# A change to a kernel

A Trainium2 kernel in raw Bass. Each change is traced through the code before it is run; then its result is given, and at the end why.

## The inputs

From the reference program:

~~~python
kernel_name = 'mk_macaron_d1_jaxref_r8_0dd04a'
~~~

The reference program's inputs, by name, type and shape:

~~~text
L0_attn_x: float32 [1, 2048, 128]
L0_attn_in_w: float32 [128, 512]
L0_attn_conv_w: float32 [256, 1, 4]
L0_attn_conv_b: float32 [256]
L0_attn_x_proj_w: float32 [256, 96]
L0_attn_dt_w: float32 [64, 256]
L0_attn_dt_b: float32 [256]
L0_attn_A_log: float32 [256, 16]
L0_attn_D: float32 [256]
L0_attn_out_w: float32 [256, 128]
L0_attn_norm_w: float32 [128]
L0_ffn_Wqkv: float32 [6, 128, 3072]
L0_ffn_q_scale: float32 [6, 64]
L0_ffn_k_scale: float32 [6, 64]
L0_ffn_Wo: float32 [6, 1024, 128]
L0_ffn_ln_g: float32 [6, 128]
L0_ffn_ln_b: float32 [6, 128]
L0_ffn_W1: float32 [6, 128, 682]
L0_ffn_b1: float32 [6, 682]
L0_ffn_W2: float32 [6, 341, 128]
L0_ffn_b2: float32 [6, 128]
~~~

## The kernel

This version passes the check below. Parts that the changes do not touch are left out, as marked.

~~~python
import numpy as np
import concourse.bass as bass
from concourse import mybir
from contextlib import ExitStack
F32 = mybir.dt.float32
F32R = mybir.dt.float32r
BF16 = mybir.dt.bfloat16
ALU = mybir.AluOpType
ACT = mybir.ActivationFunctionType
AX = mybir.AxisListType
L = 2048
D = 128
NT = 16
NL = 6
N = NT * NL
RAMP = 28
H = 16
# ... lines 18 to 23 stand in the diff
NM = 45
def build(nc, xT, consts, wqk, wvo, w1, w2, lpar, qks, mpar, in_w, xp_w, dt_w, out_w, out):
    ctx = ExitStack()
    with ctx:
        def sb(name, shape, dt=F32):
            return ctx.enter_context(nc.sbuf_tensor(name, shape, dt))
# ... lines 30 to 43 stand in the diff
        MX = sb("MX", [128, 2, 16])
        SM = sb("SM", [128, 2, 16])
        RI = sb("RI", [128, 2, 16])
        WH, WL = sb("WH", [128, 4096], F32R), sb("WL", [128, 4096], F32R)
        XH, XL = sb("XH", [128, 1536], F32R), sb("XL", [128, 1536], F32R)
        W1H, W1L = sb("W1H", [128, 682], F32R), sb("W1L", [128, 682], F32R)
        XNH, XNL = sb("XNH", [128, 512], F32R), sb("XNL", [128, 512], F32R)
        ARENA = sb("ARENA", [128, 33762])
        VT1 = sb("VT1", [128, 2048])
        MD = nc.dram_tensor("MD", (NL, 128, 2048), F32, kind="Internal").ap()
        EB = sb("EB", [128, 3])
        eps, lnb, eps2 = EB[:, 0:1], EB[:, 1:2], EB[:, 2:3]
        PS = ctx.enter_context(nc.psum_tensor("PS", [128, 4, 1024], F32))
        PSB = PS[:, :, :].rearrange("p s (h n) -> p (s h) n", h=2)
        top = [0]
        def take(n):
            top[0] += n
            assert top[0] <= 33762, top[0]
            return ARENA[:, top[0] - n:top[0]]
        def heads(ap, n=H):
            return ap.rearrange("p (h d) -> p h d", h=n)
        def bc(ap, n):
            return ap.unsqueeze(2).broadcast_to([128, ap.shape[1], n])
        def by_pairs(ap):
            return ap.rearrange("p (h t) -> p h t", h=8)
        def by_halves(ap):
            return ap.rearrange("p (s j k) -> p s j k", s=2, j=H)
        def tables(act):
            return act.add_instruction(mybir.InstLoadActFuncSet(
                name=nc.get_next_instruction_name(), act_func_set_id=EXP_LN, ins=[], outs=[]))
        A, B = take(L + 1), take(L + 1)
# ... lines 75 to 89 left out
        QKR = take(1280)
# ... lines 91 to 101 left out
        assert top[0] <= 2 * (L + 1) + 6336
        top[0] = 2 * (L + 1) + 6336
        UC, RES, DL, DU = (take(2 * L).rearrange("p (c b t) -> p c b t", c=4, b=2) for _ in range(4))
        Y = DU
        ST = [take(1024).rearrange("p (b t) -> p b t", b=2) for _ in range(3)]
        BC = [take(1024) for _ in range(3)]
        CS = take(32)
        MW = take(256 + 256 + 256)
        DTW, OTW, DG = MW[0:65, 0:256], MW[:, 256:512], MW[:, 512:768]
        top[0] = 28354
        INW, SQX = take(512), take(1536)
        top[0] = 15554
        XCM = take(L)
        HR, SEL = WH[:, 0:L], WL[:, 0:32]
        NA = MP[:, M_AL:M_AL + 32]
        PSF = PS[:, :, :].rearrange("p s n -> p (s n)")
        SXT, RST, XCT = SQ[:, 0:512], SQ[:, 512:1024], T2[:, 0:512]
        def unit_tiles(u):
            return range(4 * u, 4 * u + 4) if u < UNITS - 2 else range(2 * u + N - 2 * UNITS, 2 * u + N - 2 * UNITS + 2)
        def unit(u):
            if u < UNITS - 2:
                return 512 * (u % 4), 512, slice(0, 512)
            o = 256 * (u - UNITS + 2)
            return 1536 + o, 256, slice(o, o + 256)
        const0_in, tab_in, const_in, out_put = (sem(n) for n in ("const0_in", "tab_in", "const_in", "out_put"))
        x_in = [sem(f"x_in{c}") for c in range(4)]
        ws_in = [sem(f"ws_in{g}") for g in range(2)]
        vo_in, mv_done, mv_ev, mv_put, mv_in, qk_in = (sem(n) for n in (
            "vo_in", "mv_done", "mv_ev", "mv_put", "mv_in", "qk_in"))
# ... lines 131 to 138 stand in the diff
        w_hi, w_lo = ([sem(f"{n}{g}") for g in ("q", "k", "va", "vb")] for n in ("w_hi", "w_lo"))
        q_done, k_done, va_done, vb_done = sem("q_done"), sem("k_done"), sem("va_done"), sem("vb_done")
        q_sq, k_sq, q_rot, k_rot, q_add, k_add, q_ss, k_ss = (sem(a + b) for b in (
            "_sq", "_rot", "_add", "_ss") for a in "qk")
        ss_max, ss_ln, rn_done, q_nrm, k_nrm, va_ev, vb_ev = (sem(n) for n in (
            "ss_max", "ss_ln", "rn_done", "q_nrm", "k_nrm", "va_ev", "vb_ev"))
        qT_done, kT_done, PT_done = (sem(n + "_done") for n in ("qT", "kT", "PT"))
        qT_ev, kT_ev, PT_ev, o_ev = (sem(n + "_ev") for n in ("qT", "kT", "PT", "o"))
        car_done, car_ev = sem("car_done"), sem("car_ev")
        S_done, mx_done, sub_done, exp_done, sm_done, ri_done = (sem(n + "_done") for n in (
            "S", "mx", "sub", "exp", "sm", "ri"))
        p_nrm, pv_done, oT_done, res_done = (sem(n) for n in ("p_nrm", "pv_done", "oT_done", "res_done"))
        f_mu, f_sq, f_var, f_ln, f_rs, f_xm, f_hi, f_lo, f_y, f_done = (
            sem("f_" + n) for n in ("mu", "sq", "var", "ln", "rs", "xm", "hi", "lo", "y", "done"))
        b_mul, b_add = sem("b_mul"), sem("b_add")
        f_hg, f_gelu, f_h = ([sem(f"f_{n}{j}") for j in range(3)] for n in ("hg", "gelu", "h"))
        w2_half, b2_half, x_half = sem("w2_half"), sem("b2_half"), sem("x_half")
        m_sel, m_na, m_neg, m_one = (sem("m_" + n) for n in ("sel", "na", "neg", "one"))
        m_mu, m_xc, m_sq, m_var, m_lnh, m_lnr, m_rh, m_rs, m_hb, m_xn, m_xs = (sem("m_" + n) for n in (
            "mu", "xc", "sq", "var", "lnh", "lnr", "rh", "rs", "hb", "xn", "xs"))
        m_u, m_g, m_c0, m_cv, m_uc, m_re, m_xp, m_xd, m_xh, m_xl = (sem("m_" + n) for n in (
            "u", "g", "c0", "cv", "uc", "re", "xp", "xd", "xh", "xl"))
        m_dt, m_min, m_ex, m_sp, m_dl, m_du, m_dw = (sem("m_" + n) for n in (
            "dt", "min", "ex", "sp", "dl", "du", "dw"))
        m_bc, m_bev, m_cs, m_pr, m_dg, m_y, m_yd, m_out, m_done = (sem("m_" + n) for n in (
            "bc", "bev", "cs", "pr", "dg", "y", "yd", "out", "done"))
        m_da, m_db, m_sc = ([sem(f"m_{n}{b}") for b in range(2)] for n in ("da", "db", "sc"))
        def mean_in(pe, r, c):
            if r == 0:
# ... lines 168 to 179 left out
        def tensor_stack(pe, r):
            n0, c0, l0 = N * r, UNITS * r, NL * r
            def after_tile(eng, sem, n):
                if n >= 0:
                    eng.wait_ge(sem, n0 + min(n, N - 1) + 1)
            def after_chunk(eng, sem, c):
                if c >= 0:
                    eng.wait_ge(sem, c0 + min(c, N // 4 - 1) + 1)
# ... lines 188 to 199 left out
            def q_project(n):
# ... lines 201 to 217 left out
                pe.wait_ge(w_lo[0], l0 + n // NT + 1)
# ... lines 219 to 223 left out
            def k_project(n):
# ... lines 225 to 234 left out
                pe.wait_ge(w_lo[1], l0 + n // NT + 1)
# ... lines 236 to 244 left out
            def v_project_high(n):
# ... lines 246 to 248 left out
                pe.wait_ge(w_lo[3], l0 + n // NT + 1)
                after_tile(pe, sub_done, n - 1)
                project(n, 3, 3, vb_done)
            def v_project_low(n):
# ... lines 253 to 255 left out
                pe.wait_ge(w_lo[2], l0 + n // NT + 1)
# ... lines 257 to 282 left out
            def transposes(slot, src, done):
                for j in range(8):
                    last = nc.tensor.transpose(PS[:, slot, 128 * j:128 * j + 128], src[:, 128 * j:128 * j + 128], ident)
                last.then_inc(done, 1)
            def q_transpose(n):
                if not 0 <= n < N:
                    return
                pe.wait_ge(q_nrm, n0 + n + 1)
                if n == 0:
                    pe.wait_ge(car_ev, n0 + 1)
                after_tile(pe, PT_ev, n - 2)
                if n == 1:
                    pe.wait_ge(va_ev, n0 + 1)
                transposes(2, QN[n % 2], qT_done)
            def k_transpose(n):
                if not 0 <= n < N:
                    return
                pe.wait_ge(k_nrm, n0 + n + 1)
                if n == 0:
                    pe.wait_ge(k_rot, n0 + 2)
                if n == 1:
                    pe.wait_ge(vb_ev, n0 + 1)
                if r == 0 and n % NT == 2:
                    pe.wait_ge(b_add, n // NT + 1)
                after_tile(pe, o_ev, n - 2)
                if n % 4 == 2:
                    after_chunk(pe, res_done, (n - 3) // 4)
                if n % 4 == 3:
                    after_chunk(pe, f_xm, (n - 4) // 4)
                if n % 4 == 0:
# ... lines 313 to 319 stand in the diff
                    pe.wait_ge(pad_set, r + 1)
                    pe.wait_ge(i_done, 4 * r + 3)
                    if r == 0:
                        pe.wait_ge(mv_ev, 2)
                    nc.tensor.matmul(PSB[:, 5, 0:256], conv_m, prev[:, :, 128:160], start=True, stop=True).then_inc(car_done, 1)
                    return
                pe.wait_ge(kT_ev, n0 + n)
                after_chunk(pe, f_h[2], (n - 5) // 4)
                nc.tensor.matmul(PSB[:, 2, 0:256], conv_m, prev[:, :, 128:160], start=True, stop=True).then_inc(car_done, 1)
            def score_tiles(n, pairs, slot=3):
                q, kt = heads(QT[n % 2], 8), by_pairs(KT[n % 2])
                for hp in pairs:
                    for win in range(4):
                        for par in range(2):
                            a, b, c = 64 * par, 64 * par + 64, 512 * par + 64 * hp
                            last = nc.tensor.matmul(
                                PS[32 * win:32 * win + 32, slot, c:c + 64], q[a:b, hp, 32 * win:32 * win + 32],
                                kt[a:b, hp, 32 * win:32 * win + 64], start=False, stop=True, skip_group_check=True)
                return last
            def score_masks(n, slot=3):
                for win in range(4):
                    pick = 32 * (n % NT == 0 and win == 0)
                    for par in range(2):
                        a, b = 64 * par, 64 * par + 64
                        nc.tensor.matmul(
                            PS[32 * win:32 * win + 32, slot, 512 * par:512 * par + 512], MK[a:b, pick:pick + 32],
                            MK[a:b, 64:128].unsqueeze(1).broadcast_to([64, 8, 64]), start=True, stop=False,
                            skip_group_check=True)
            def scores(n):
# ... lines 349 to 352 left out
                pe.wait_ge(car_ev, n0 + n + 1)
                if n == 0:
                    pe.wait_ge(i_done, 4 * r + 4)
                    if r == 0:
                        pe.wait_ge(masks_set, 1)
# ... lines 358 to 365 left out
                if n == 0:
                    pe.wait_ge(w_lo[3], l0 + 1)
# ... lines 368 to 383 left out
            def values(n):
# ... lines 385 to 388 left out
                if n % 4 == 2:
                    pe.wait_ge(car_ev, n0 + n + 3)
# ... lines 391 to 404 left out
            def centre_product(u, bank):
                q0, w, o = unit(u)
                nc.tensor.matmul(PSB[:, bank, 0:w], centre, B[:, q0:q0 + w], start=True, stop=True).then_inc(f_mu, 1)
# ... lines 408 to 448 left out
            def ffn_up0(x):
# ... lines 450 to 453 left out
                pe.wait_ge(w1_lo, l0 + c // 4 + 1)
                pe.wait_ge(qT_ev, n0 + x + 5)
                up_products(c, 0, 2 * 2)
            def ffn_up1(x):
# ... lines 458 to 461 left out
                pe.wait_ge(w1_lo, l0 + c // 4 + 1)
                pe.wait_ge(vb_ev, n0 + x + 5)
                up_products(c, 1, 2 * 3)
            def ffn_up2(x):
# ... lines 466 to 469 left out
                pe.wait_ge(w1_lo, l0 + c // 4 + 1)
                pe.wait_ge(kT_ev, n0 + x + 5)
                up_products(c, 2, 2 * 1)
            def down_products(u, bank):
                q0, w, x = unit(u)
                if u >= UNITS - 2:
                    pe.wait_ge(x_half, 5 * r + u - 4 * (NL - 1) + 1)
# ... lines 477 to 484 left out
            def ffn_down(x):
# ... lines 486 to 492 left out
                if c // 4 == NL - 1:
                    pe.wait_ge(w2_half, r + 1)
                down_products(c, 3)
            def finish_tiles():
                def tile(sem, n):
                    pe.wait_ge(sem, n0 + n + 1)
                def units(sem, u):
                    pe.wait_ge(sem, c0 + u + 1)
# ... lines 501 to 515 left out
                tile(car_ev, 95)
# ... lines 517 to 654 left out
        def tensor_mamba(pe):
# ... lines 656 to 705 left out
            def spread(k):
# ... lines 707 to 714 left out
                for j in range(2):
                    one = SEL[64:128, n + 16 * j:n + 16 * j + 1].broadcast_to([64, 128])
# ... lines 717 to 752 left out
        def scalar_stack(act, r):
            n0, c0, l0 = N * r, UNITS * r, NL * r
# ... lines 755 to 759 left out
            def rsqrt_in(c):
# ... lines 761 to 765 left out
                act.activation(RSI[c], RSI[c], ACT.Exp, scale=-0.5).then_inc(i_rs, 1)
            def high_input(k):
# ... lines 768 to 777 left out
                act.activation(XH[:, x], A[:, q0:q0 + 512], ACT.Copy).then_inc(x_hi, 1)
# ... lines 779 to 781 left out
            def high_weights(l, g):
                s = slice(1024 * g, 1024 * g + 1024)
                if g < 2:
                    act.wait_ge(ws_in[g], 16 * (l0 + l + 1))
                    if l:
                        act.wait_ge((q_done, k_done)[g], n0 + NT * l)
                    act.activation(WH[:, s], WS[:, s], ACT.Copy).then_inc(w_hi[g], 1)
# ... lines 789 to 796 left out
                act.activation(WH[:, s], MS[:, 1024 * (g - 2):1024 * (g - 2) + 1024], ACT.Copy).then_inc(w_hi[g], 1)
            def keep_merged(n):
# ... lines 799 to 804 left out
                act.activation(MS[:, 1024 * t:1024 * t + 1024], PS[:, 3, :], ACT.Copy).then_inc(mv_ev, 1)
            def keep_first(t):
                act.wait_ge(mv_done, t + 1)
                act.activation(MS[:, 1024 * t:1024 * t + 1024], PS[:, 3 - t, :], ACT.Copy).then_inc(mv_ev, 1)
# ... lines 809 to 811 left out
            def split_v_high(x):
                if 0 <= x < N - NT and x % NT == NT - 1:
                    if r == 0 and x // NT + 1 == NL - 1:
                        act.wait_ge(mv_put, 16 * NL)
# ... lines 816 to 822 left out
            def split_up(l):
                act.wait_ge(w1_in, 16 * (l0 + l + 1))
# ... lines 825 to 829 left out
                act.activation(W1H[:, :], W1, ACT.Copy, scale=LP[:, l * NP + P_G:l * NP + P_G + 1]).then_inc(w1_hi, 1)
# ... lines 831 to 852 left out
            def inverse_norms(n):
# ... lines 854 to 856 left out
                act.activation(SL[:, n % 2, :], SS[:, n % 2, :], ACT.Ln, scale=65536.0).then_inc(ss_ln, 1)
# ... lines 858 to 861 left out
                act.activation(RN[:, n % 2, :], SL[:, n % 2, :], ACT.Exp, scale=-0.5, bias=lnb).then_inc(rn_done, 1)
            def v_evacuate_low(n, slot=2):
# ... lines 864 to 868 left out
                act.activation(VT[n % 2][:, 0:1024], PS[:, slot, :], ACT.Copy).then_inc(va_ev, 1)
                if n == 0:
                    v_evacuate_high(0, 1)
            def v_evacuate_high(n, slot=3):
                if not 0 <= n < N or n == 0 and slot == 3:
                    return
                act.wait_ge(vb_done, n0 + n + 1)
                if n >= 2:
                    act.wait_ge(v_in[n % 2], 256 * ((n0 + n) // 2))
                act.activation(VT[n % 2][:, 1024:2048], PS[:, slot, :], ACT.Copy).then_inc(vb_ev, 1)
            def q_evacuate(n, slot=2):
                if not 0 <= n < N:
                    return
                act.wait_ge(qT_done, n0 + n + 1)
                if n >= 2:
                    act.wait_ge(S_done, n0 + n - 1)
                act.activation(QT[n % 2], PS[:, slot, :], ACT.Copy).then_inc(qT_ev, 1)
            def k_evacuate(n, slot=1):
                if not 0 <= n < N:
                    return
                act.wait_ge(kT_done, n0 + n + 1)
                if n >= 2:
                    act.wait_ge(S_done, n0 + n - 1)
                if n >= 1:
                    act.wait_ge(car_ev, n0 + n)
                act.activation(by_pairs(KT[n % 2])[:, :, 32:160], by_pairs(PS[:, slot, :]), ACT.Copy).then_inc(kT_ev, 1)
            def carry_evacuate(n):
                if not 0 <= n < N:
                    return
# ... lines 898 to 906 stand in the diff
            def exponentials(n):
                if not 0 <= n < N:
                    return
                act.wait_ge(sub_done, n0 + n + 1)
                if n >= 1:
                    act.wait_ge(PT_done, n0 + n)
                else:
                    act.wait_ge(q_add, n0 + 2)
                act.activation(by_halves(P), SB.rearrange("p (j s k) -> p s j k", j=H, s=2), ACT.Exp,
                               scale=8.0).then_inc(exp_done, 1)
            def p_evacuate(n, slot=2):
                if not 0 <= n < N:
                    return
                act.wait_ge(PT_done, n0 + n + 1)
                if n >= 1:
                    act.wait_ge(pv_done, n0 + n)
                act.activation(PTS, PS[:, slot, :], ACT.Copy).then_inc(PT_ev, 1)
            def o_evacuate(n, bank=2):
                if not 0 <= n < N:
                    return
                act.wait_ge(pv_done, n0 + n + 1)
                if n >= 4:
                    act.wait_ge(oT_done, c0 + n // 4)
                act.activation(OT4[:, 128 * (n % 4):128 * (n % 4) + 128], PSB[:, bank, 0:128], ACT.Copy).then_inc(o_ev, 1)
            def square(u, bank):
                q0, w, x = unit(u)
                act.wait_ge(f_mu, c0 + u + 1)
                if u >= UNITS - 2:
                    act.wait_ge(k_ss, n0 + N)
# ... lines 936 to 942 left out
            def inverse_root(u, bank):
# ... lines 944 to 948 left out
                act.activation(rs, rs, ACT.Exp, scale=-0.5).then_inc(f_rs, 1)
# ... lines 950 to 952 left out
            def high_part(u):
# ... lines 954 to 959 left out
                act.activation(XNH[:, x], xc, ACT.Copy).then_inc(f_hi, 1)
# ... lines 961 to 963 left out
            def gelu(u, j, bank):
                fn, (q0, w, x) = CH[j][1], unit(u)
                l = min(u // 4, NL - 1)
# ... lines 967 to 969 left out
                if r == 0 and u % 4 == 0 and u // 4 < NL:
# ... lines 971 to 991 left out
            if r == 0:
                act.wait_ge(eps_set, 1)
# ... lines 994 to 1086 left out
            if r == 0:
# ... lines 1088 to 1090 left out
                act.activation(MRH[:, 0:1536], MRH[:, 0:1536], ACT.Exp, scale=-0.5).then_inc(m_rh, 1)
                act.activation(NA, NA, ACT.Exp).then_inc(m_na, 1)
                for a in (64, 96):
                    last = act.activation(SEL[a:a + 32, :], ident[a:a + 32, a:a + 32], ACT.Copy)
                last.then_inc(m_sel, 1)
        def norm_logs(act, c, bank):
            s = slice(512 * c, 512 * c + 512)
            act.wait_ge(m_var, c + 1)
            act.activation(MRH[:, s], PSB[:, bank, :], ACT.Ln, bias=eps2, scale=1.0 + 1e-5).then_inc(m_lnh, 1)
            act.activation(MRS[:, s], PSB[:, bank, :], ACT.Ln, bias=eps).then_inc(m_lnr, 1)
        def scalar_mamba(act):
            chunks = [slice(512 * c, 512 * c + 512) for c in range(4)]
            def first_taps(c):
                for b in (1, 0):
                    act.wait_ge(m_u, 2 * c + 2 - b)
                    act.activation(UC[:, c, b, :], PSB[:, 4 * b + c, :], ACT.Identity,
                                   scale=MP[:, M_CW + 4 * b + 3:M_CW + 4 * b + 4],
# ... lines 1108 to 1113 left out
            act.activation(MRH[:, chunks[3]], MRH[:, chunks[3]], ACT.Exp, scale=-0.5).then_inc(m_rh, 1)
            first_taps(1)
            act.wait_ge(m_lnr, 3)
            act.activation(MRS[:, 0:1536], MRS[:, 0:1536], ACT.Exp, scale=-0.5).then_inc(m_rs, 1)
            first_taps(2)
            act.wait_ge(m_lnr, 4)
            act.activation(MRS[:, chunks[3]], MRS[:, chunks[3]], ACT.Exp, scale=-0.5).then_inc(m_rs, 1)
            first_taps(3)
            def keep_high(c):
                act.wait_ge(m_xp, c + 1)
                act.activation(HR[64:96, chunks[c]], PSB[64:96, 4 + c, :], ACT.Copy).then_inc(m_xh, 1)
# ... lines 1125 to 1143 left out
            def evacuate(k):
# ... lines 1145 to 1150 left out
                act.activation(BC[k % 3], PSF[:, 1024 * (k % 2):1024 * (k % 2) + 1024], ACT.Copy).then_inc(m_bev, 1)
            def keep_state(k):
                if k < 48:
# ... lines 1154 to 1157 left out
                    act.activation(CS[:, 2 * n:2 * n + 2], ST[k % 3][:, :, 511], ACT.Copy).then_inc(m_cs, 1)
            def decay(k, b):
# ... lines 1160 to 1162 left out
                act.activation(PSB[:, 4 + b, :], DL[:, h, b, :], ACT.Exp,
                               scale=NA[:, 16 * b + n:16 * b + n + 1]).then_inc(m_da[b], 1)
# ... lines 1165 to 1167 left out
            for k in range(64):
                decay(k, 0)
                if k:
                    keep_state(k - 1)
                decay(k, 1)
                if k < 63:
                    evacuate(k + 1)
        def layer_tables(l, g):
            scale = QKR[:, (l - 1) * 256:l * 256] if l else QKS[:, :]
            nc.vector.tensor_tensor(
                TAB[:, g, :, :], tab0[:, 256 * g:256 * g + 256].rearrange("p (a b) -> p a b", a=4),
                scale.rearrange("p (a b) -> p a b", a=4), ALU.mult).then_inc(tab_set, 1)
        def vector_stack(dve, r):
            n0, c0, l0 = N * r, UNITS * r, NL * r
            def scale_in(c):
                q0, rs = 512 * c, RSI[c]
                dve.wait_ge(i_rs, 4 * r + c + 1)
                nc.vector.tensor_tensor(A[0:64, q0:q0 + 512], PS[0:64, c, 0:512], rs[0:64, :], ALU.mult)
                nc.vector.tensor_tensor(A[64:128, q0 + 1:q0 + 513], PS[64:128, c, 0:512], rs[64:128, :],
                                        ALU.mult).then_inc(i_done, 1)
            def w1_low(l):
                dve.wait_ge(w1_hi, l0 + l + 1)
                nc.vector.scalar_tensor_tensor(W1L[:, :], W1, LP[:, l * NP + P_G:l * NP + P_G + 1], W1H[:, :].bitcast(F32),
                                               ALU.mult, ALU.subtract).then_inc(w1_lo, 1)
            def fold_bias(n):
                if r == 1 or not 0 <= n < N or n % NT != 1:
                    return
                l = n // NT
                par = LP[:, l * NP + P_BA:l * NP + P_BA + 6].rearrange("p (h j) -> p h j", h=2)
                add = PSB[:, 3, 0:6].rearrange("p (h j) -> p h j", h=2)
                dve.wait_ge(b_mul, l + 1)
                nc.vector.tensor_tensor(par[:, :, 0:2], par[:, :, 0:2], add[:, :, 0:2], ALU.add)
                nc.vector.tensor_tensor(par[0:85, :, 2], par[0:85, :, 2], add[0:85, :, 2], ALU.add).then_inc(b_add, 1)
            def first_low(g):
                s = slice(1024 * g, 1024 * g + 1024)
                dve.wait_ge(w_hi[g], l0 + 1)
                nc.vector.tensor_tensor(WL[:, s], MS[:, 1024 * (g - 2):1024 * (g - 2) + 1024], WH[:, s].bitcast(F32),
                                        ALU.subtract).then_inc(w_lo[g], 1)
# ... lines 1206 to 1217 stand in the diff
            def q_rotate2(n):
                if not 0 <= n < N:
                    return
                if n > 1:
                    dve.wait_ge(k_add, n0 + n)
                elif n == 0:
                    dve.wait_ge(i_done, 4 * r + 3)
                nc.vector.tensor_tensor(halves(P if n == 1 else T2), halves(PS[:, 0, :])[:, :, ::-1, :], table(n, 1),
                                        ALU.mult).then_inc(q_rot, 1)
            def k_rotate1(n):
                if not 0 <= n < N:
                    return
                dve.wait_ge(k_sq, n0 + n + 1)
                if n >= 2:
                    dve.wait_ge(kT_done, n0 + n - 1)
                nc.vector.tensor_tensor(halves(KN[n % 2]), halves(PS[:, 0 if n > 1 else 1, :]), table(n, 2), ALU.mult)
            def k_rotate2(n):
                if not 0 <= n < N:
                    return
                if n == 1:
                    dve.wait_ge(k_add, n0 + 1)
                else:
# ... lines 1240 to 1249 stand in the diff
                if n == 0 and r == 1:
                    mamba_residual(dve, 3, 7)
                dve.wait_ge(q_sq, n0 + n + 1)
                if n >= 2:
                    dve.wait_ge(ss_ln, n0 + n - 1)
                nc.vector.tensor_reduce(SS[:, n % 2, 0:16], heads(SQ), AX.X, ALU.add).then_inc(q_ss, 1)
            def k_sums(n):
                if not 0 <= n < N:
                    return
                dve.wait_ge(k_sq, n0 + n + 1)
                nc.vector.tensor_reduce(SS[:, n % 2, 16:32], heads(SQ if n > 1 else SB), AX.X, ALU.add).then_inc(k_ss, 1)
            def floor_sums(n):
                if not 0 <= n < N:
                    return
                dve.wait_ge(k_ss, n0 + n + 1)
                nc.vector.tensor_scalar_max(SS[:, n % 2, :], SS[:, n % 2, :], 1e-24).then_inc(ss_max, 1)
            def row_max(n, slot=3):
                if not 0 <= n < N:
                    return
                dve.wait_ge(S_done, n0 + n + 1)
                nc.vector.tensor_reduce(MX[:, n % 2, :], heads(PS[:, slot, :]), AX.X, ALU.max).then_inc(mx_done, 1)
            def subtract_max(n, slot=3):
                if not 0 <= n < N:
                    return
                dve.wait_ge(mx_done, n0 + n + 1)
                if n >= 1:
                    dve.wait_ge(exp_done, n0 + n)
                nc.vector.tensor_tensor(heads(SB), heads(PS[:, slot, :]), bc(MX[:, n % 2, :], 64),
                                        ALU.subtract).then_inc(sub_done, 1)
# ... lines 1279 to 1287 left out
            def unit_residual(u, bank):
                q0, w, x = unit(u)
                dve.wait_ge(oT_done, c0 + u + 1)
                nc.vector.tensor_tensor(B[0:64, q0:q0 + w], PSB[0:64, bank, 0:w], A[0:64, q0:q0 + w], ALU.add)
                nc.vector.tensor_tensor(B[64:128, q0 + 1:q0 + w + 1], PSB[64:128, bank, 0:w], A[64:128, q0 + 1:q0 + w + 1],
# ... lines 1293 to 1305 left out
            def half_input(u):
                q0, w, x = unit(u)
                k = u - 4 * (NL - 1)
                dve.wait_ge(res_done, c0 + u + 1)
                nc.vector.scalar_tensor_tensor(X[0:64, q0:q0 + w], B[0:64, q0:q0 + w], 0.5, X[0:64, q0:q0 + w],
                                               ALU.mult, ALU.add)
                nc.vector.scalar_tensor_tensor(X[64:128, q0:q0 + w], B[64:128, q0 + 1:q0 + w + 1], 0.5,
                                               X[64:128, q0:q0 + w], ALU.mult, ALU.add).then_inc(x_half, 1)
            def ffn_normalise(x):
                if 0 <= x < N and x % 4 == 3:
                    normalise(x // 4, 3)
                    if x // NT == NL - 1:
                        half_input(x // 4)
            def gate(u, j, bank):
                fn, (q0, w, x) = CH[j][1], unit(u)
                l = min(u // 4, NL - 1)
# ... lines 1322 to 1338 left out
            def half_output(u, bank):
                q0, w, x = unit(u)
                b2 = LP[:, (NL - 1) * NP + P_B2:(NL - 1) * NP + P_B2 + 1]
                dve.wait_ge(f_y, c0 + u + 1)
                dve.wait_ge(b2_half, 1)
                dve.wait_ge(x_half, 5 * r + u - 4 * (NL - 1) + 1)
# ... lines 1345 to 1348 left out
                                               X[0:64, q0:q0 + w], ALU.add, ALU.add)
                nc.vector.scalar_tensor_tensor(X[64:128, q0:q0 + w], PSB[64:128, bank, 0:w], b2[64:128, :],
                                               X[64:128, q0:q0 + w], ALU.add, ALU.add).then_inc(f_done, 1)
            def ffn_residual(x):
                if not 0 <= x < N or x % 4 != 3:
                    return
                c = x // 4
                l, q0 = c // 4, 512 * (c % 4)
                if l == NL - 1:
                    half_output(c, 3)
                    return
                par = LP[:, l * NP:(l + 1) * NP]
                dve.wait_ge(f_y, c0 + c + 1)
                nc.vector.scalar_tensor_tensor(A[0:64, q0:q0 + 512], PSB[0:64, 3, :], par[0:64, P_B2:P_B2 + 1],
                                               B[0:64, q0:q0 + 512], ALU.add, ALU.add)
                nc.vector.scalar_tensor_tensor(A[64:128, q0 + 1:q0 + 513], PSB[64:128, 3, :],
                                               par[64:128, P_B2:P_B2 + 1], B[64:128, q0 + 1:q0 + 513],
                                               ALU.add, ALU.add).then_inc(f_done, 1)
                if c % 4 == 3:
                    w1_low(l + 1)
                    if l + 1 == NL - 1:
                        dve.wait_ge(w2_in[1], 16 * (3 * r + 3))
                        nc.vector.tensor_scalar(W2[1], W2[1], 0.5, None, ALU.mult, ALU.bypass).then_inc(w2_half, 1)
            nc.vector.memset(A[64:128, 0:1], 0.0)
            scale_in(0)
            if r == 0:
                dve.wait_ge(tab_in, 32)
                for g in range(4):
                    layer_tables(0, g)
# ... lines 1378 to 1387 stand in the diff
                    if r == 0:
# ... lines 1389 to 1394 stand in the diff
                k_rotate2(s - 19)
                k_sums(s - 19)
                row_sums(s - 21)
                floor_sums(s - 19)
                if s == 18 + 2:
                    first_low(2)
                    first_low(3)
                gate0(s - 24)
                gate1(s - 24)
                gate2(s - 24)
                q_rotate1(s - 18)
                q_rotate2(s - 18)
                q_sums(s - 18)
                fold_bias(s - 20)
                ffn_residual(s - 24)
                row_max(s - 20)
                ffn_normalise(s - 23)
                subtract_max(s - 20)
                k_rotate1(s - 18)
            u = UNITS - 3
            k_rotate2(95)
            k_sums(95)
            floor_sums(95)
            residual(91)
            row_sums(93)
            row_max(94)
            subtract_max(94)
            normalise(u, 3)
            half_input(u)
# ... lines 1424 to 1457 left out
        def vector_mamba(dve):
# ... lines 1459 to 1502 left out
            for g in range(4):
                layer_tables(0, g)
# ... lines 1505 to 1526 left out
            def drive(k):
# ... lines 1528 to 1537 left out
                if k % 4 == 3:
                    dve.wait_ge(m_sc[1], k - 1)
                    nc.vector.tensor_tensor(DB[k % 2], DU[:, k // 16, :, :],
                                            PSB[:, 2 * (k % 2):2 * (k % 2) + 1, :].broadcast_to([128, 2, 512]),
# ... lines 1542 to 1584 left out
        def pool_stack(pool, r):
            n0, c0, l0 = N * r, UNITS * r, NL * r
# ... lines 1587 to 1593 left out
            def low_weights(l, g):
                s = slice(1024 * g, 1024 * g + 1024)
                src = WS[:, s] if g < 2 else MS[:, 1024 * (g - 2):1024 * (g - 2) + 1024]
                pool.wait_ge(w_hi[g], l0 + l + 1)
# ... lines 1598 to 1634 left out
            def p_normalise(n):
# ... lines 1636 to 1638 left out
                nc.gpsimd.tensor_tensor(
                    by_halves(P), by_halves(P), RI[:, n % 2, :].unsqueeze(1).unsqueeze(3).broadcast_to([128, 2, H, 32]),
# ... lines 1641 to 1648 left out
            if r == 0:
                nc.gpsimd.memset(V3[2], 0.0)
                nc.gpsimd.memset(KT[1], 0.0).then_inc(pad_set, 1)
# ... lines 1652 to 1654 left out
            if r == 1:
# ... lines 1656 to 1658 left out
                nc.gpsimd.memset(KT[1], 0.0).then_inc(pad_set, 1)
# ... lines 1660 to 1694 left out
        def pool_mamba(pool):
# ... lines 1696 to 1720 left out
            def read_out(k):
# ... lines 1722 to 1725 left out
                c = BC[k % 3][:, 512:1024].unsqueeze(1).broadcast_to([128, 2, 512])
# ... lines 1727 to 1732 left out
        def sync_stack(sp, r):
            n0, c0, l0 = N * r, UNITS * r, NL * r
# ... lines 1735 to 1741 left out
                sp.dma_start(W1, w1[l]).then_inc(w1_in, 16)
            def put_merged(l):
                sp.wait_ge(mv_ev, 2 * l + 2)
                sp.dma_start(MD[l], MS).then_inc(mv_put, 16)
            def load_merged(l):
                sp.dma_start(MS, MD[l]).then_inc(mv_in, 16)
            def spread(n, a):
                p, c = slice(32 * a, 32 * a + 32), slice(512 * a, 512 * a + 512)
                for j in range(4):
                    dst = V4[n % 2][p, 512 * j:512 * j + 512] if j < 3 else V3[n % 3][p, :]
                    sp.dma_start(dst, VT[n % 2][32 * j:32 * j + 32, c]).then_inc(v_in[n % 2], 16)
            def spread_values(n):
                if n == 0 and r == 0:
                    sp.wait_ge(mv_done, 2)
                if n >= 2:
                    sp.wait_ge(pv_done, n0 + n - 1)
                sp.wait_ge(vb_ev, n0 + n + 1)
                for a in (2, 3):
                    spread(n, a)
                sp.wait_ge(va_ev, n0 + n + 1)
                for a in (0, 1):
                    spread(n, a)
            if r == 1:
                load_projection(0)
                sp.wait_ge(mv_put, 16 * NL)
                load_merged(0)
            else:
                sp.dma_start(WS[:, 0:1024], wqk[0, :, 0:1024]).then_inc(ws_in[0], 16)
                sp.dma_start(C[:, 512:1664], consts[:, 512:1664]).then_inc(tab_in, 16)
# ... lines 1771 to 1776 stand in the diff
            for l in range(2):
                load_down(l)
            if r == 1:
                sp.wait_ge(m_out, 4)
            sp.dma_start(QKR, qks[:, 256:NL * 256]).then_inc(qk_in, 16)
            for n in range(N):
                spread_values(n)
                l, T = divmod(n, NT)
                if r == 0 and n == 0:
                    put_merged(0)
                if l + 1 < NL and T == 2:
                    for g in range(2):
                        sp.wait_ge(w_lo[g], l0 + l + 1)
                    if r == 0:
                        sp.dma_start(WS, wvo[l + 1]).then_inc(vo_in, 16)
                    else:
                        load_projection(l + 1)
                        for g in range(2, 4):
                            sp.wait_ge(w_lo[g], l0 + l + 1)
                        load_merged(l + 1)
                if l + 1 < NL and T == 10 and r == 0:
                    sp.wait_ge(mv_done, 2 * l + 4)
                    load_projection(l + 1)
                    put_merged(l + 1)
                if l + 1 < NL and T == 12:
                    sp.wait_ge(w1_lo, l0 + l + 1)
                    if r == 0:
                        sp.wait_ge(b_add, l + 1)
                    load_up(l + 1)
                if 1 <= l < NL - 1 and T == 13:
# ... lines 1807 to 1810 left out
        def _(sp):
            sp.dma_start(C[:, 0:512], consts[:, 0:512]).then_inc(const0_in, 16)
# ... lines 1813 to 1830 left out
        def _(act):
            scalar_stack(act, 0)
            act.wait_ge(f_done, UNITS)
            scalar_mamba(act)
            scalar_stack(act, 1)
        @block.tensor
        def _(pe):
            tensor_stack(pe, 0)
            pe.wait_ge(f_done, UNITS)
            tensor_mamba(pe)
            tensor_stack(pe, 1)
        @block.vector
        def _(dve):
            vector_stack(dve, 0)
            dve.wait_ge(f_done, UNITS)
            vector_mamba(dve)
            vector_stack(dve, 1)
        @block.gpsimd
        def _(pool):
            nc.gpsimd.memset(eps, 1e-5)
            nc.gpsimd.memset(eps2, 1e-10)
            nc.gpsimd.memset(lnb, float(8 * np.log(2.0))).then_inc(eps_set, 1)
            pool_stack(pool, 0)
            pool.wait_ge(f_done, UNITS)
            pool_mamba(pool)
            pool_stack(pool, 1)
def shape_constants():
    half = np.arange(0, 64, 2, dtype=np.float32)
    inv = (np.float32(1.0) / np.float32(10000.0) ** (half / np.float32(64))).astype(np.float64)
# ... lines 1860 to 1873 stand in the diff
            m[a, a] = m[b, b] = c[d] * g[d]
            m[b, a] = s[d] * g[d]
            m[a, b] = -s[d] * g[d]
    i, j = np.arange(32)[:, None], np.arange(64)[None, :]
    ok = (i <= j) & (j <= i + 32)
    pick = np.zeros((64, 64))
    pick[np.arange(64), np.arange(64)] = 1
# ... lines 1881 to 1887 stand in the diff
    a = {k: np.asarray(v) for k, v in inputs.items()}
    f = {k[len("L0_ffn_"):]: v for k, v in a.items() if k.startswith("L0_ffn_")}
    m = {k[len("L0_attn_"):]: v for k, v in a.items() if k.startswith("L0_attn_")}
    consts = shape_constants()
    wq = f["Wqkv"]
    wqk = wq[:, :, :2048]
    wv = wq[:, :, 2048:].reshape(NL, 128, 8, 2, 64).transpose(0, 3, 2, 4, 1)
    wo = f["Wo"].reshape(NL, 8, 2, 64, 128).transpose(0, 2, 1, 3, 4)
    wvo = np.stack([w.reshape(NL, 4, 2, 2, 64, 128).transpose(0, 3, 4, 2, 1, 5) for w in (wv, wo)], 3).reshape(NL, 128, 2048)
    w2 = np.zeros((NL, 384, 128), wq.dtype)
    w2[:, :341] = f["W2"]
    w2 = w2.reshape(NL, 3, 128, 128).transpose(0, 2, 1, 3).reshape(NL, 128, 384)
    lpar = np.zeros((128, NL, NP), wq.dtype)
    lpar[:, :, P_G], lpar[:, :, P_B], lpar[:, :, P_B2] = f["ln_g"].T, f["ln_b"].T, f["b2"].T
    for j, (f0, fn) in enumerate(CH):
        lpar[:fn, :, P_BA + j] = f["b1"][:, f0:f0 + fn].T
        lpar[:fn, :, P_BG + j] = f["b1"][:, 341 + f0:341 + f0 + fn].T
    swap = np.r_[32:64, 0:32]
    qs, ks = f["q_scale"], f["k_scale"]
    qks = np.stack([qs, qs[:, swap], ks, ks[:, swap]], 1).reshape(1, NL * 256)
    qks = np.ascontiguousarray(np.broadcast_to(qks, (128, NL * 256)))
    mpar = np.zeros((128, NM), wq.dtype)
    mpar[:, M_NW] = m["norm_w"]
    for b in range(2):
        s = slice(128 * b, 128 * b + 128)
        mpar[:, M_CB + b], mpar[:, M_D + b] = m["conv_b"][s], m["D"][s]
        mpar[:, M_CW + 4 * b:M_CW + 4 * b + 4] = m["conv_w"][s, 0]
        mpar[:, M_AL + 16 * b:M_AL + 16 * b + 16] = m["A_log"][s]
    def halves(w):
        return w.reshape(2, 128, -1).transpose(1, 0, 2).reshape(128, -1)
    arrays = {
        "xT": m["x"][0].T, "consts": consts, "wqk": wqk, "wvo": wvo, "w1": f["W1"], "w2": w2,
        "lpar": lpar.reshape(128, NL * NP), "qks": qks, "mpar": mpar, "in_w": m["in_w"],
        "xp_w": halves(m["x_proj_w"]), "dt_w": np.concatenate([m["dt_w"], m["dt_b"][None]], 0), "out_w": halves(m["out_w"]),
# ... lines 1922 to 1924 left out
    for k in list(arrays):
        v = np.ascontiguousarray(arrays.pop(k))
# ... lines 1927 to 1931 left out
    return np.ascontiguousarray(r.results[0]["out_0"].T).reshape(1, L, D)
~~~

## The check

Each version is built for the chip and then run in the instruction-level simulator with its race detector on. The run must end, and the outputs must be finite and agree with the reference within bounds. A version can fail by a data race, a semaphore race, a deadlock, NaN or inf, wrong values, a read of memory that it has not written, or a refusal by the build. The simulator fills memory that was never written with NaN and refuses most reads of bytes that still belong to an earlier tile.

## Change 1, to the kernel above

~~~diff
--- before.py
+++ after.py
@@ -18,6 +18,7 @@
 UNITS = N // 4 + 1
 CH = [(0, 128), (128, 128), (256, 85)]
 EXP_LN = 6
+TG = 8
 P_G, P_B, P_B2, P_BA, P_BG = 0, 1, 2, 3, 6
 NP = 9
 M_NW, M_CB, M_D, M_CW, M_AL = 0, 1, 3, 5, 13
@@ -30,14 +31,14 @@
         def sem(name):
             return ctx.enter_context(nc.semaphore("s_" + name))
         X = sb("X", [128, L])
-        C = sb("C", [128, 512 + 1024 + 128])
+        C = sb("C", [128, 512 + 2048 + 128 + 1])
         ident, onesd, centre, conv_m = (C[:, 128 * i:128 * i + 128] for i in range(4))
-        tab0 = C[:, 512:1536]
+        tab0, fall = C[:, 640:2688], C[:, 2688:2689]
         MK = sb("MK", [128, 128], BF16)
         LP = sb("LP", [128, NL * NP])
         QKS = sb("QKS", [128, 256])
         MP = sb("MP", [128, NM])
-        TAB = sb("TAB", [128, 4, 4, 64])
+        TAB = sb("TAB", [128, TG, 4, 64])
         SS = sb("SS", [128, 2, 32])
         SL = sb("SL", [128, 2, 32])
         RN = sb("RN", [128, 2, 32])
@@ -131,8 +132,8 @@
         w2_in = [sem(f"w2_in{i}") for i in range(2)]
         w1_in, inw_in, mw_in = sem("w1_in"), sem("inw_in"), sem("mw_in")
         v_in = [sem(f"v_in{i}") for i in range(2)]
-        eps_set, pad_set, masks_set, edge_set, tab_set = (sem(n) for n in (
-            "eps_set", "pad_set", "masks_set", "edge_set", "tab_set"))
+        eps_set, pad_set, masks_set, late_in, tab_set = (sem(n) for n in (
+            "eps_set", "pad_set", "masks_set", "late_in", "tab_set"))
         i_mu, i_sq, i_var, i_ln, i_rs, i_done = (sem("i_" + n) for n in (
             "mu", "sq", "var", "ln", "rs", "done"))
         x_hi, x_lo, w1_hi, w1_lo = (sem(n) for n in ("x_hi", "x_lo", "w1_hi", "w1_lo"))
@@ -313,7 +314,7 @@
                     after_chunk(pe, f_done, (n - 5) // 4)
                 transposes(1, KN[n % 2], kT_done)
             def carry(n):
-                if not 0 <= n < N or n % 4:
+                if not 0 <= n < N or n % TG:
                     return
                 prev = by_pairs(KT[(n - 1) % 2])
                 if n == 0:
@@ -898,9 +899,9 @@
                 dst, prev = by_pairs(KT[n % 2])[:, :, 0:32], by_pairs(KT[(n - 1) % 2])[:, :, 128:160]
                 if n >= 2:
                     act.wait_ge(S_done, n0 + n - 1)
-                if n % 4 == 0:
-                    act.wait_ge(car_done, (n0 + n) // 4 + 1)
-                    act.activation(dst, by_pairs(PSB[:, 2 if n else 5, 0:256]), ACT.Copy).then_inc(car_ev, 1)
+                if n % TG == 0:
+                    act.wait_ge(car_done, (n0 + n) // TG + 1)
+                    act.activation(dst, by_pairs(PSB[:, 2 if n else 5, 0:256]), ACT.Copy, scale=fall).then_inc(car_ev, 1)
                 else:
                     act.wait_ge(kT_ev, n0 + n)
                     act.activation(dst, prev, ACT.Copy).then_inc(car_ev, 1)
@@ -1206,12 +1207,12 @@
             def halves(ap):
                 return ap.rearrange("p (h s d) -> p h s d", s=2, d=32)
             def table(n, j):
-                return TAB[:, n % 4, j, :].rearrange("p (s d) -> p s d", s=2).unsqueeze(1).broadcast_to([128, H, 2, 32])
+                return TAB[:, n % TG, j, :].rearrange("p (s d) -> p s d", s=2).unsqueeze(1).broadcast_to([128, H, 2, 32])
             def q_rotate1(n):
                 if not 0 <= n < N:
                     return
                 dve.wait_ge(q_sq, n0 + n + 1)
-                dve.wait_ge(tab_set, 4 * (l0 + n // NT) + n % 4 + 1)
+                dve.wait_ge(tab_set, TG * (l0 + n // NT) + n % TG + 1)
                 if n >= 2:
                     dve.wait_ge(qT_done, n0 + n - 1)
                 nc.vector.tensor_tensor(halves(QN[n % 2]), halves(PS[:, 0, :]), table(n, 0), ALU.mult)
@@ -1240,10 +1241,10 @@
                     dve.wait_ge(q_add, n0 + n + 1)
                 nc.vector.tensor_tensor(halves(T2), halves(PS[:, 0 if n > 1 else 1, :])[:, :, ::-1, :], table(n, 3),
                                         ALU.mult).then_inc(k_rot, 1)
-                if n % NT >= NT - 4 and n // NT + 1 < NL:
+                if n % NT >= NT - TG and n // NT + 1 < NL:
                     dve.wait_ge(k_rot, n0 + n + 1)
                     dve.wait_ge(qk_in, 16 * (r + 1))
-                    layer_tables(n // NT + 1, n % 4)
+                    layer_tables(n // NT + 1, n % TG)
             def q_sums(n):
                 if not 0 <= n < N:
                     return
@@ -1378,10 +1379,10 @@
             scale_in(1)
             if r == 1:
                 gate_out(dve, 3)
-            nc.vector.memset(B[64:128, 0:1], 0.0).then_inc(edge_set, 1)
+            nc.vector.memset(B[64:128, 0:1], 0.0)
             scale_in(2)
             if r == 0:
-                nc.vector.tensor_copy(MK[:, :], C[:, 1536:1664]).then_inc(masks_set, 1)
+                nc.vector.tensor_copy(MK[:, :], C[:, 512:640]).then_inc(masks_set, 1)
             for s in range(114):
                 if s == 18 + 2:
                     scale_in(3)
@@ -1389,6 +1390,11 @@
                         dve.wait_ge(const_in, 32)
                         b2 = LP[:, (NL - 1) * NP + P_B2:(NL - 1) * NP + P_B2 + 1]
                         nc.vector.tensor_scalar(b2, b2, 0.5, None, ALU.mult, ALU.bypass).then_inc(b2_half, 1)
+                if s == 18 + 3:
+                    if r == 0:
+                        dve.wait_ge(late_in, 16)
+                    for g in range(4, TG):
+                        layer_tables(0, g)
                 if s == 18 + 4:
                     w1_low(0)
                 residual(s - 23)
@@ -1771,6 +1777,7 @@
                 sp.dma_start(QKS[:, :], qks[:, 0:256]).then_inc(tab_in, 16)
                 sp.dma_start(WS[:, 1024:2048], wqk[0, :, 1024:2048]).then_inc(ws_in[1], 16)
                 sp.dma_start(VO0, wvo[0]).then_inc(vo_in, 16)
+                sp.dma_start(C[:, 1664:2689], consts[:, 1664:2689]).then_inc(late_in, 16)
                 for a, b in ((LP[:, :], lpar), (MP[:, :], mpar)):
                     sp.dma_start(a, b).then_inc(const_in, 16)
             load_up(0)
@@ -1860,14 +1867,14 @@
     base = ((half + 0.4 * 64) / (1.4 * 64)).astype(np.float64)
     two = lambda a, b: np.concatenate([a, b], 1)
     tabs = []
-    for g in range(4):
+    for g in range(TG):
         pos = 128 * g + np.arange(128, dtype=np.float64)[:, None]
-        ang, decay = pos * inv, base ** ((pos - 256) / 16)
+        ang, decay = pos * inv, base ** ((pos - 64 * TG) / 16)
         cos, sin = np.cos(ang), np.sin(ang)
         tabs += [two(cos, cos) * two(decay, decay), two(-sin, sin) * two(decay, decay),
                  two(cos, cos) / two(decay, decay), two(-sin, sin) / two(decay, decay)]
     m = np.zeros((128, 128))
-    c, s, g = np.cos(512 * inv), np.sin(512 * inv), base ** 32
+    c, s, g = np.cos(128 * TG * inv), np.sin(128 * TG * inv), base ** (4 * TG)
     for o in (0, 64):
         for d in range(32):
             a, b = o + d, o + 32 + d
@@ -1881,7 +1888,7 @@
     mask = np.where(np.concatenate([ok, ok & (j >= 32)], 0), 0, -1e30)
     masks = [np.concatenate([x, x], 0) for x in (pick, mask)]
     eye, mean = np.eye(128), np.full((128, 128), 1 / 128)
-    return np.concatenate([eye, mean, eye - mean, m] + tabs + masks, 1).astype(np.float32)
+    return np.concatenate([eye, mean, eye - mean, m] + masks + tabs + [np.tile(base, 4)[:, None] ** (4 * TG)], 1).astype(np.float32)
 def kernel(**inputs):
     import concourse.bacc as _bacc
     from concourse.bass_utils import run_bass_kernel_spmd as _run
~~~

### Trace

1. Diff hunks.
- `TG = 8` is added.
- `C` grows to 2689 columns, with `tab0` at 640:2688 and `fall` at 2688. `TAB` doubles.
- `edge_set` becomes `late_in`.
- The PE `carry` now runs every TG tiles.
- `carry_evacuate` uses TG and adds `scale=fall`.
- `table` and the `tab_set` threshold use TG.
- `layer_tables` runs in the last TG tiles of a layer.
- The memset of B loses its increment, and `MK` copies from 512:640.
- At s == 21, four more tables are built after `late_in`.
- SP gains the DMA of `C[:, 1664:2689]`.
- The host constants are reordered and rescaled.

2. Column map. The host emits 512 + masks 128 + 8*256 + 1 = 2689 columns. The DMA of 0:512 brings the matrices, and 512:1664 brings the masks and tables 0..3 (640 + 1024 = 1664). The DMA of 1664:2689 brings tables 4..7 and `fall`. The DMAs neither overlap nor leave a hole, and the mask source 512:640 agrees.

3. Space. In bytes per partition:
- ARENA 135048, X 8192, WH/WL 32768, XH/XL 12288
- W1H/L 5456, XNH/L 4096, VT1 8192, C 10756
- MK 256, LP 216, QKS 1024, MP 180, TAB 8192
- small tiles 768 + 384 + 12

The total is 227828 of 229376 active bytes. The version before held 219632, already above 208 KiB, so the descriptor carveout was not binding on it. 1548 bytes remain, and the printed lines show no further tile. It fits if the full 224 KiB is available.

4. Does the arithmetic of the carry hold? A table period is now 1024 positions, and decay is base^(pos/16), so K needs base^64. `conv_m` carries base^(4*8) = base^32 and `fall` carries another base^32, giving base^64. The rotation angle uses 128*TG = 1024. Partition d%32 matches `np.tile(base, 4)`. The smallest base is 0.4/1.4 = 0.286, and base^-32 is about 3e17, well inside fp32. A [128,1] scale is a legal ScalarE operand. Values are right.

5. `tab_set` counts.
- Pass 0: prologue 4, plus s=21 makes 8. `q_rotate1(3)` at s=21 wants 4. `q_rotate1(4)` at s=22 wants 5 and finds 8.
- Tiles 8..15 rebuild slots 0..7 after their `k_rotate2`, giving 9..16. Tile 16 wants 9.
- After five rebuilds the count is 48. Mamba adds 4, making 52. Pass 1 tile 0 wants 49, and at s=21 the count reaches 56.
- Slot g is last used in its layer by tile 8+g, and the rebuild follows `k_rotate2(n)`.

Counts and slots agree.

6. `car_done`. Carries run at n = 0, 8, ..., 88, which is 12 per pass. The wait is (n0+n)//8+1, giving 1, 2, ..., 12. Pass 1 starts at 96//8+1 = 13. No cycle arises from it. Tiles 4, 12, ... now take the plain-copy branch with `kT_ev`, as other tiles do.

7. `edge_set`. No removed line waited on it, so untouched text holds no wait on that name, or the build would fail on an undefined name. Equally, `late_in` is a new name, so its only waiter is the printed DVE `dve.wait_ge(late_in, 16)` at s == 21.

8. Who orders the read of `fall` on ScalarE? At n = 0, `n % TG == 0` holds, so the instruction is `act.activation(dst, by_pairs(PSB[:, 5, 0:256]), ACT.Copy, scale=fall)`. Its printed waits are `car_done >= 1` only, since n >= 2 is false. `car_done` comes from PE `carry(0)`, after `pad_set`, `i_done` 3 and `mv_ev` 2. `i_done` 3 is `scale_in(2)`, issued by DVE before the s loop, so none of these follows `late_in`.

9. Could DVE's wait at s = 21 reach it another way? `scores(0)` waits `car_ev >= n0+1`, which this activation gives. `row_max(0)` runs at s = 20 and waits `S_done` 1. So DVE reaches its `late_in` wait only after the evacuation of carry 0. The sole wait on `late_in` lies behind the read, and a chain in the needed direction is impossible.

10. Could another DMA's semaphore stand in? `const_in` and the up-weight load come later on the same SP queue. The Trainium skill's DMA page says that completion is not FIFO per issuing engine, and that only the full count of 16 shows a DMA's data has landed. No printed wait on those semaphores, on ScalarE or in what `car_done` follows, comes ahead of the read. The read at n = 0 is therefore unordered with the write of `C[:, 2688:2689]`. The padding makes the product zero, yet the instruction still reads the scale. If the read came first, it would be a read of memory that was never written. With normal timing the megabytes of earlier work probably let the transfer land.

11. At n = 8 the read is safe. Tile 4's rotations need `tab_set` 5, built after the `late_in` wait, and tile 8's keys follow through PE.

12. Waits lost with `carry(12)`: `kT_ev` and `after_chunk(pe, f_h[2], 1)`. `k_transpose(12)` is covered by `f_done` of chunk 1. `values(10)` writes bank 2 for `o_evacuate` and must precede `k_transpose(12)` (`o_ev`, n-2). `values(10)` waits `car_ev` 13, which formerly implied `f_h[2]` and now, of those two waits, implies only `kT_ev` 12. On DVE `row_sums(10)` precedes `gate2(7)` at s = 31, so the softmax chain does not imply the gate's read of bank 2. Lines 385 to 388 are left out, so this second bank hazard stays possible, not shown.

13. Weighing. The unordered read of `fall` at tile 0 stands on printed lines and is met first. The bank 2 hazard at tile 10 comes later and is of the same kind. Counts, values and layout hold, and space is tight but adds up. The forecast is a data race between the DMA into `C[:, 2688]` and ScalarE's first carry evacuation. A read of unwritten bytes is the less likely face of it.

Verdict before the run: it fails with a data race (chance of passing: 12 in 100).

### Result

The version failed with a data race.

~~~text
RaceCondition: Single-core race (core 0)
READ(C) without proper synchronization with prior op WRITE(C) that updates s_late_in to 16, but this READ only waited on s_late_in >= 0. The prior op is SDMA packets on HWDGE queue of SP (qSPDynamicHW) engines 0,1,2,3,4,5,6,7,8,9,10,11,12,13,14,15 (#10 on engine 0).
Prior Instruction I-62 :  SP DMACopy out=[dt.float32@C_set+1664:[[2689, 128], [1, 1025]]] in=[dt.float32@in_consts_set+1664:[[2689, 128], [1, 1025]]] queue=qSPDynamicHW mode=Copy oob_is_err=True cce_op=AluOpType.bypass single_packet=False ant_dge_precooked=True  update:S[s_late_in]+=16
Current Instruction I-3908 : ACT Activation wait:S[s_car_done]>=1 out=[dt.float32@ARENA_set+20674:[[33762, 128], [160, 8], [1, 32]]] in=[dt.float32@PS_set+2560:[[4096, 128], [1, 256]], 0, dt.float32@C_set+2688:[[2689, 128], [1, 1]], 0] func=ActivationFunctionType.Copy  update:S[s_car_ev]++1
~~~

## Trying a fix

Steps 8 to 10 found it: I-3908, waiting only on s_car_done>=1, reads column 2688 of C while I-62 writes it, s_late_in awaited at 0. The patch gives ScalarE the wait for the full 16 itself. Step 12's lost f_h[2] wait, a likely second race, is restored too.

~~~diff
--- before.py
+++ after.py
@@ -315,4 +315,7 @@
                 transposes(1, KN[n % 2], kT_done)
             def carry(n):
+                if 0 <= n < N and n % TG == 4:
+                    pe.wait_ge(kT_ev, n0 + n)
+                    after_chunk(pe, f_h[2], (n - 5) // 4)
                 if not 0 <= n < N or n % TG:
                     return
@@ -901,4 +904,5 @@
                     act.wait_ge(S_done, n0 + n - 1)
                 if n % TG == 0:
+                    act.wait_ge(late_in, 16)
                     act.wait_ge(car_done, (n0 + n) // TG + 1)
                     act.activation(dst, by_pairs(PSB[:, 2 if n else 5, 0:256]), ACT.Copy, scale=fall).then_inc(car_ev, 1)
~~~

ScalarE now waits for the whole DMA before any read of `fall`; the printed SP lines issue that DMA without a wait, so no cycle arises. TensorE regains at tiles 4, 12, 20 the two waits that the old carry made, at the same place; with them `values(10)` follows the gate's reads of bank 2. Neither adds a count or space. The risk left is an ordering in left-out lines, or the SBUF total. Chance of passing: 85 in 100.

The patched version passed the check.

The run confirms a cure for the unordered read of `fall`; the patched version was not run on a chip. The tile 0 wait suffices; later ones are redundant. The `carry` hunk adds waits beyond the reported race. It guesses at left-out lines, and no run tested it alone. "at tiles 4, 12, 20 the two waits" is false for tile 4: `(4 - 5) // 4` is -1, so `after_chunk` emits none.

## Why change 1 failed

The DMA page of the Trainium skill gives the rule: only the full 16, no intermediate value, shows that all of a DMA's data landed. The old evacuation read no such operand and needed no wait for such a DMA. The chip has no such order either. Visible harm is unclear (not run): the pass-0 carry multiplies `KT[1]` zeros, so a stale finite scale still gives zero, while stale NaN or inf bytes would spoil it.

The trace in hindsight. The forecast was right. Steps 8 and 9 decided it. The recount of space (227828 bytes), of `tab_set` (48, 52, 56) and of the 12 carries per pass agrees. Step 12 rested on left-out lines of `values`: the failing run reported another race, and the patched version restores the dropped waits. Step 3's fit is confirmed by the build.

To carry over. When a change gives an instruction a new operand loaded by its own DMA, check that the first reader on each engine is ordered after a wait for that DMA's full count, made by that engine or by another whose later signal the reader waits for; a wait that lies behind the reader itself gives no such order.
